# Rescheduling of the combine/store table (with a separate table for the last early image) and of the expert turn/down stages, with their two PSUM banks exchanged

A Trainium2 kernel in raw Bass, reviewed for correctness before it was run.

## The reference

~~~python
import numpy as np
import jax
import jax.numpy as jnp
def _softmax(x, axis=-1):
    return jax.nn.softmax(x, axis=axis)
def _gelu(x):
    return jax.nn.gelu(x, approximate=True)
def _silu(x):
    return jax.nn.silu(x)
def _sigmoid(x):
    return jax.nn.sigmoid(x)
def _layernorm(x, axis=-1, eps=1e-05):
    m = jnp.mean(x, axis=axis, keepdims=True)
    v = jnp.var(x, axis=axis, keepdims=True)
    return (x - m) / jnp.sqrt(v + eps)
def _scatter_add(tgt, idx, src, axis=0):
    return tgt.at[idx].add(src)
def _segment_sum(src, seg, n):
    return jax.ops.segment_sum(src, seg, n)
kernel_name = 'mk_conv_attn_hybrid_d2_conv_nchw256_r4_57004c'
def setup_inputs(seed: int=0):
    np.random.seed(seed)
    _w = jnp.asarray
    def _rec_inputs():
        import jax
        import jax.numpy as jnp
        _gk = jax.random.key(seed)
        x = -0.0002023 + 1 * jax.random.normal(jax.random.fold_in(_gk, 1), (8, 64, 56, 56), jnp.float32)
        return x
    x = _rec_inputs()
    def _L0_conv_setup():
        import jax, jax.numpy as jnp
        import numpy as np
        KH, KW = (3, 3)
        PAD = 1
        STRIDE = 1
        IN_CH, OUT_CH = (64, 64)
        SPARSITY = 0.9
        key = jax.random.key(seed)
        kx, kw, km = jax.random.split(key, 3)
        x = jax.random.normal(kx, (8, IN_CH, 56, 56), dtype=jnp.float32)
        in_feats = IN_CH * KH * KW
        w_dense = jax.random.normal(kw, (OUT_CH, in_feats), dtype=jnp.float32) * 0.05
        mask = (jax.random.uniform(km, (OUT_CH, in_feats)) > SPARSITY).astype(jnp.float32)
        weight = w_dense * mask
        return {'x': x, 'weight': weight}
    _L0_conv_all = _L0_conv_setup()
    _L0_conv_in = {k: v for k, v in _L0_conv_all.items() if k in ('weight',)}
    del _L0_conv_all
    def _L1_attn_setup():
        import jax, jax.numpy as jnp
        import numpy as np
        B, S, D = (4, 1024, 64)
        key = jax.random.key(seed)
        ks = jax.random.split(key, 7)
        s = 1.0 / np.sqrt(D)
        return {'x': jax.random.normal(ks[0], (B, S, D), dtype=jnp.float32), 'Wq': jax.random.normal(ks[1], (D, D), dtype=jnp.float32) * s, 'bq': jax.random.normal(ks[2], (D,), dtype=jnp.float32) * s, 'Wk': jax.random.normal(ks[3], (D, D), dtype=jnp.float32) * s, 'bk': jax.random.normal(ks[4], (D,), dtype=jnp.float32) * s, 'Wv': jax.random.normal(ks[5], (D, D), dtype=jnp.float32) * s, 'bv': jax.random.normal(ks[6], (D,), dtype=jnp.float32) * s}
    _L1_attn_all = _L1_attn_setup()
    _L1_attn_in = {k: v for k, v in _L1_attn_all.items() if k in ('Wq', 'bq', 'Wk', 'bk', 'Wv', 'bv')}
    del _L1_attn_all
    def _L1_ffn_setup():
        import jax, jax.numpy as jnp
        import numpy as np
        D_MODEL = 64
        N_EXPERTS = 16
        HIDDEN = 128
        SCALE = 0.02
        key = jax.random.key(seed)
        ks = jax.random.split(key, 5)
        x = jax.random.normal(ks[0], (4, 2048, D_MODEL), dtype=jnp.float32)
        gate_w = jax.random.normal(ks[1], (D_MODEL, N_EXPERTS), dtype=jnp.float32) * SCALE
        gate_b = jnp.zeros((N_EXPERTS,), dtype=jnp.float32)
        w1 = jax.random.normal(ks[2], (N_EXPERTS, D_MODEL, HIDDEN), dtype=jnp.float32) * SCALE
        w2 = jax.random.normal(ks[3], (N_EXPERTS, D_MODEL, HIDDEN), dtype=jnp.float32) * SCALE
        w3 = jax.random.normal(ks[4], (N_EXPERTS, HIDDEN, D_MODEL), dtype=jnp.float32) * SCALE
        return {'x': x, 'gate_w': gate_w, 'gate_b': gate_b, 'w1': w1, 'w2': w2, 'w3': w3}
    _L1_ffn_all = _L1_ffn_setup()
    _L1_ffn_in = {k: v for k, v in _L1_ffn_all.items() if k in ('gate_w', 'gate_b', 'w1', 'w2', 'w3')}
    del _L1_ffn_all
    return {'x': x, 'L0_conv_weight': _L0_conv_in['weight'], 'L1_attn_Wq': _L1_attn_in['Wq'], 'L1_attn_bq': _L1_attn_in['bq'], 'L1_attn_Wk': _L1_attn_in['Wk'], 'L1_attn_bk': _L1_attn_in['bk'], 'L1_attn_Wv': _L1_attn_in['Wv'], 'L1_attn_bv': _L1_attn_in['bv'], 'L1_ffn_gate_w': _L1_ffn_in['gate_w'], 'L1_ffn_gate_b': _L1_ffn_in['gate_b'], 'L1_ffn_w1': _L1_ffn_in['w1'], 'L1_ffn_w2': _L1_ffn_in['w2'], 'L1_ffn_w3': _L1_ffn_in['w3']}
def reference(x, L0_conv_weight, L1_attn_Wq, L1_attn_bq, L1_attn_Wk, L1_attn_bk, L1_attn_Wv, L1_attn_bv, L1_ffn_gate_w, L1_ffn_gate_b, L1_ffn_w1, L1_ffn_w2, L1_ffn_w3):
    import jax
    import jax.numpy as jnp
    def _L0_conv_ref(x, weight):
        import jax, jax.numpy as jnp
        import numpy as np
        KH, KW = (3, 3)
        PAD = 1
        STRIDE = 1
        IN_CH, OUT_CH = (64, 64)
        SPARSITY = 0.9
        patches = jax.lax.conv_general_dilated_patches(x, filter_shape=(KH, KW), window_strides=(STRIDE, STRIDE), padding=((PAD, PAD), (PAD, PAD)))
        B, F, Ho, Wo = patches.shape
        out = jnp.einsum('of,bfp->bop', weight, patches.reshape(B, F, Ho * Wo))
        return out.reshape(B, weight.shape[0], Ho, Wo)
    def _L1_attn_ref(x, Wq, bq, Wk, bk, Wv, bv):
        import jax, jax.numpy as jnp
        import numpy as np
        B, S, D = (4, 1024, 64)
        q = jnp.einsum('bsd,ed->bse', x, Wq) + bq
        k = jnp.einsum('bsd,ed->bse', x, Wk) + bk
        v = jnp.einsum('bsd,ed->bse', x, Wv) + bv
        scale = 1.0 / jnp.sqrt(jnp.float32(x.shape[-1]))
        scores = jnp.einsum('bqd,bkd->bqk', q, k) * scale
        attn = jax.nn.softmax(scores, axis=-1)
        return jnp.einsum('bqk,bkd->bqd', attn, v)
    def _L1_ffn_ref(x, gate_w, gate_b, w1, w2, w3):
        import jax, jax.numpy as jnp
        import numpy as np
        D_MODEL = 64
        N_EXPERTS = 16
        HIDDEN = 128
        SCALE = 0.02
        n_experts = w1.shape[0]
        logits = jnp.einsum('bsd,de->bse', x, gate_w) + gate_b
        probs = jax.nn.softmax(logits, axis=-1)
        top_probs, top_idx = jax.lax.top_k(probs, 2)
        top_probs = top_probs / jnp.sum(top_probs, axis=-1, keepdims=True)
        dispatch = jnp.sum(jax.nn.one_hot(top_idx, n_experts, dtype=x.dtype) * top_probs[..., None], axis=-2)
        h1 = jnp.einsum('bsd,edh->bseh', x, w1)
        h2 = jnp.einsum('bsd,edh->bseh', x, w2)
        hidden = jax.nn.silu(h1) * h2
        expert_out = jnp.einsum('bseh,eho->bseo', hidden, w3)
        return jnp.einsum('bseo,bse->bso', expert_out, dispatch)
    def _gn(v, G=32, eps=1e-05):
        B_, C_, H_, W_ = v.shape
        g = v.reshape(B_, G, C_ // G, H_, W_)
        m = jnp.mean(g, axis=(2, 3, 4), keepdims=True)
        s = jnp.var(g, axis=(2, 3, 4), keepdims=True)
        return ((g - m) / jnp.sqrt(s + eps)).reshape(v.shape)
    def _ln_c(v, eps=1e-06):
        m = jnp.mean(v, axis=1, keepdims=True)
        s = jnp.var(v, axis=1, keepdims=True)
        return (v - m) / jnp.sqrt(s + eps)
    def _ln_t(v, eps=1e-05):
        m = jnp.mean(v, axis=-1, keepdims=True)
        s = jnp.var(v, axis=-1, keepdims=True)
        return (v - m) / jnp.sqrt(s + eps)
    def _to_tokens(v):
        B_, C_, H_, W_ = v.shape
        return v.reshape(B_, C_, H_ * W_).transpose(0, 2, 1)
    def _from_tokens(t, like):
        B_, C_, H_, W_ = like.shape
        return t.transpose(0, 2, 1).reshape(B_, C_, H_, W_)
    x = x + _L0_conv_ref(_gn(x), L0_conv_weight)
    t = _to_tokens(x)
    t = t + _L1_attn_ref(_ln_t(t), L1_attn_Wq, L1_attn_bq, L1_attn_Wk, L1_attn_bk, L1_attn_Wv, L1_attn_bv)
    t = t + _L1_ffn_ref(_ln_t(t), L1_ffn_gate_w, L1_ffn_gate_b, L1_ffn_w1, L1_ffn_w2, L1_ffn_w3)
    x = _from_tokens(t, x)
    return x
_drawn_inputs = setup_inputs
def setup_inputs(seed=0):
    import zlib
    import numpy as np
    out = dict(_drawn_inputs(seed))
    spreads = {'L1_ffn_gate_b': (0.0, 0.8)}
    factors = {'L1_attn_bq': 3.664,
     'L1_attn_bk': 8.0,
     'L1_ffn_gate_w': 8.0,
     'L1_ffn_w1': 8.0,
     'L1_ffn_w2': 8.0,
     'L1_ffn_w3': 8.0}
    for name, (base, spread) in spreads.items():
        noise = np.random.default_rng([zlib.crc32(name.encode()), seed]).standard_normal(out[name].shape)
        drawn = base * np.exp(spread * noise) if base else spread * noise
        out[name] = jnp.asarray(drawn.astype(out[name].dtype))
    for name, factor in factors.items():
        out[name] = (out[name] * factor).astype(out[name].dtype)
    return out
~~~

## The kernel before

This version passed the check below.

Parts that the change does not touch are left out, as marked.

~~~python
import concourse.bass as bass
from concourse import mybir
from contextlib import ExitStack
f32 = mybir.dt.float32
f32r = mybir.dt.float32r
i32 = mybir.dt.int32
u32 = mybir.dt.uint32
ALU = mybir.AluOpType
ACT = mybir.ActivationFunctionType
AX = mybir.AxisListType
BATCHES, CHANNELS, SIDE = 8, 64, 56
TOKENS = SIDE * SIDE
ROWS = 8
CHUNK = ROWS * SIDE
CHUNKS = TOKENS // CHUNK
ALL = BATCHES * CHUNKS
TILE = 112
PER = CHUNK // TILE
TILES = TOKENS // TILE
PAD = SIDE + 2
TAPS = 9
KERNEL = 3
EXPERTS, HIDDEN, TOP = 16, 128, 2
SLOTS = 128
SORTED_MOST = TOP * TOKENS // SLOTS + EXPERTS - 1
SLICE = -(-SORTED_MOST // CHUNKS)
PAIRS = SLICE // 2
SORTED_TILES = SLICE * CHUNKS
DIGIT = EXPERTS.bit_length() - 1
LAST_PAIRS = -(-(SORTED_MOST - SLICE * (CHUNKS - 1)) // 2)
ALL_PAIRS = PAIRS * (CHUNKS - 1) + LAST_PAIRS
FX_PARTS = ((0, 3), (3, PAIRS))
OCOLS = CHANNELS + 1
GN_EPS, LN_EPS = 1e-5, 1e-5
ONE = 1
ROWS_MOVED = 16 * TOP * PER
assert SLICE % 2 == 0 and TOKENS % CHUNK == 0 and 0 < LAST_PAIRS <= FX_PARTS[0][1]
LAG = {"pre": -CHUNKS, "post": 1, "experts": CHUNKS + 4}
SCATTERS = ((0,), (1, 2), (3, 4), (5, 6), (), (), ())
ROW, ROWS_AT = 3, (8, 13, 18, 23)
COMBINES = {5: (0, 1), 6: (2, 3), 8: (4, 5), 9: (6,)}
COMBINE_AT, COMBINED_AT = (0, 18, 21), (2, 21, 23)
LATE = ALL + 5
LATE_CHUNK = ALL - 2 * CHUNKS
LAST = LATE + 2 * CHUNKS - 1
STEPS = [(0, "pre", "normed"), (1, "pre", "conv"), (2, "pre", "convolved"), (3, "pre", "tokens"),
         (4, "post", "attended"), (4, "post", "residual"), (6, "post", "norm2a"), (7, "post", "norm2b"), (8, "post", "apply2"),
         (9, "stats", "stats"), (10, "post", "turned2"), (10, "pre", "norm1a"), (11, "post", "gate"), (11, "pre", "norm1b"),
         (12, "post", "logits"), (13, "stats", "mean"), (13, "stats", "deviation"), (14, "stats", "variance"), (14, "stats", "scale"),
         (14, "pre", "apply1"), (15, "post", "picked"), (16, "pre", "turned"), (16, "post", "compared"), (16, "post", "gate_exp"),
         (17, "post", "gates")]
EXPERT_STEPS = sorted(
    (3 + 4 * g + at, order, name, g) for g in range(PAIRS) for at, order, name in
    ((0, 1, "fx"), (1, 3, "hidden"), (2, 4, "gated"), (3, 0, "turn"), (4, 2, "down")))
QUERIES = 3
TOKS = CHUNKS + 2
KEYS = slice(1, CHANNELS)
MAXIMA = (1, 2, 2, 2) + 15 * (1,) + (2, 2, 2)
MAXIMA_ROUTING = (2, 2, 2, 2, 1, 2, 1, 1, 1, 2, 1, 1, 1, 2) + 7 * (1,)
MAX_TO = 22
GROUP = 4
Z_AFTER = 2
PROBS = 7
KEY_TILES = -(-TOKENS // 128)
GIVING = TILES - KEY_TILES
OWN = PER - GIVING
GIVEN = 128 - TILE
FILLED = GIVING * TILE // GIVEN
LAST_GROUP = KEY_TILES // GROUP * GROUP - GROUP
assert sum(MAXIMA) == TILES and sum(MAXIMA_ROUTING) == TILES
assert 0 < GIVING < PER and FILLED <= KEY_TILES - OWN
SHIFT = 23
def wait_apart(engine, sem, value):
# ... lines 74 to 84 left out
class At:
    def __init__(self, u, c):
        self.u, self.c, self.static = u, c, isinstance(c, int)
        self.n = CHUNKS * u + c
        self.attends = 0 <= u < BATCHES
        self.ahead = self.attends and not (u == BATCHES - 1 and self.static and c == CHUNKS - 1)
        self.asks = self.attends and self.n + 2 < ALL
        self.ask_at = 18 if c else 17
        self.next_u = u + 1 if self.static and c == CHUNKS - 1 else u
        self.next_c = 0 if self.static and c == CHUNKS - 1 else c + 1
    def index(self, stage):
        return min(max(self.n - LAG[stage], 0), ALL)
    def active(self, stage):
        if stage == "stats":
            return 0 <= self.u + 2 < BATCHES
        return 0 <= self.n - LAG[stage] < ALL
    def scatters(self):
        return [CHUNKS * (self.u - 1) + c for c in SCATTERS[self.c]] if 0 <= self.u - 1 < BATCHES else []
    def combines(self):
        if self.n >= LATE:
            return [(2, ALL - 2 * CHUNKS + self.n - LATE)] if self.n <= LAST else []
        image, place = (self.u - 3, self.c + CHUNKS) if self.c < 3 else (self.u - 2, self.c)
        chunks = COMBINES[place] if place in COMBINES and 0 <= image < BATCHES - 2 else ()
        return [(slot + 2 - len(chunks), CHUNKS * image + c) for slot, c in enumerate(chunks)]
    def steps(self):
        return 2 * KEY_TILES if self.n == ALL else KEY_TILES
    def moves(self):
        out = [("scatter", m, j) for m in self.scatters() for j in range(PER)]
        back = [("gather", k, j) for _, k in At(*divmod(self.n + 1, CHUNKS)).combines() for j in range(PER)]
        return out + back if self.c else back + out
    def stores(self):
        if self.attends:
            return [self] if self.active("experts") else []
        if self.n >= ALL + LAG["experts"]:
            return []
        turn = ALL + LAG["experts"] - CHUNKS
        ends = self.n in (turn - 1, ALL + LAG["experts"] - 1)
        first = self.n if self.n in (ALL, turn) else self.n - 1
        return [At(*divmod(n, CHUNKS)) for n in range(first, self.n + ends) if ALL <= n < ALL + LAG["experts"]]
    def combined_before(self):
        return sum(len(At(*divmod(n, CHUNKS)).combines()) for n in range(self.n))
    def batch(self, stage):
        return (self.n - LAG[stage]) // CHUNKS
    def pair_count(self):
        return LAST_PAIRS if self.static and self.chunk("experts") == CHUNKS - 1 else PAIRS
    def pairs_before(self):
        index = self.index("experts")
        return index // CHUNKS * ALL_PAIRS + index % CHUNKS * PAIRS
    def chunk(self, stage):
        return self.index(stage) - CHUNKS * self.batch(stage)
def alone_pairs(at):
    turn = ALL + LAG["experts"] - CHUNKS
    bodies = range(ALL, turn) if at.n < turn else range(turn, ALL + LAG["experts"])
    return [(mine, pair) for mine in (At(*divmod(n, CHUNKS)) for n in bodies) for pair in range(mine.pair_count())]
def expert_steps(at):
    if at.attends:
        return [(i, name, at, pair) for i, _, name, pair in EXPERT_STEPS
                if at.active("experts") and pair < at.pair_count()]
    if not at.active("experts"):
        return []
    steps, pairs = [], alone_pairs(at)
    here = [k for k, (mine, _) in enumerate(pairs) if mine.n == at.n]
    if here[-1] == len(pairs) - 1:
        here += [len(pairs) + k for k in range(3)]
    for place, k in enumerate(here):
        for name, behind in (("fx", 0), ("hidden", 1), ("gated", 1), ("down", 3), ("turn", 2)):
            if 0 <= k - behind < len(pairs):
# ... lines 152 to 156 left out
FIRST = At(-2, CHUNKS - 1)
LEADS = [At(-1, c) for c in range(CHUNKS)]
ZEROS_AT = (1, 2, 3, 4)
def build(nc, x, conv_w, wq, bq, wk, bk, wv, bv, gate_w, gate_b, w1, w2, w3, out):
    def scratch(name, shape):
        return nc.dram_tensor(name, shape, f32, kind="Internal").ap()
# ... lines 163 to 168 left out
    with ctx:
        def sb(name, shape, dt=f32):
            return ctx.enter_context(nc.sbuf_tensor(name, shape, dt))
        def pb(name, shape, dt=f32):
            return ctx.enter_context(nc.psum_tensor(name, shape, dt))
# ... lines 174 to 268 left out
        started = ctx.enter_context(nc.semaphore("started"))
# ... lines 270 to 281 left out
        s = {n: ctx.enter_context(nc.semaphore(n)) for n in names}
# ... lines 283 to 304 left out
        def _(sp):
# ... lines 306 to 320 left out
            def load_halo(b, c, count):
                wait_apart(sp, s["xconv_ready"], ONE + count)
                for half in range(2):
                    rows = halo(At(b - 1, c), half)
# ... lines 325 to 331 left out
            def load_slice(at, part):
# ... lines 333 to 337 left out
                if active and first < count:
# ... lines 339 to 341 left out
                    if at.active("experts"):
                        wait_apart(sp, s["fx_t_done"], ONE + at.pairs_before() + min(last, at.pair_count()))
                    last = min(last, count)
                    sp.dma_start(fx[:, 2 * first:2 * last, :, :].rearrange("p t a c -> p t (a c)"),
                                 sorted_x[b % 2][bass.ds((c * SLICE + 2 * first) * SLOTS, 2 * (last - first) * SLOTS)]
                                 .rearrange("(t p) c -> p t c", p=SLOTS)).then_inc((s["fx_a_in"], s["fx_b_in"])[part], 16)
            def load_stats(at):
                n = at.n + 2 * CHUNKS
# ... lines 350 to 359 left out
            def give(at):
                wait_apart(sp, s["xn_ready"], ONE + at.index("pre") + 1)
                for q in range(TILE // GIVEN):
                    sp.dma_start(v_s[at.batch("pre") % 2][TILE:128, q:FILLED:TILE // GIVEN, :],
                                 v_give[q * GIVEN:(q + 1) * GIVEN, :, :]).then_inc(s["given"], 16)
            def store_experts(at):
                for mine in at.stores():
                    e, b, many = mine.index("experts"), mine.batch("experts"), 2 * mine.pair_count()
                    wait_apart(sp, s["fy_ready"], ONE + mine.pairs_before() + mine.pair_count())
                    if b >= 2:
                        for parity in range(2):
                            wait_apart(sp, s[f"gathered{parity}"], moved((b - 1) * CHUNKS, parity))
                    sp.dma_start(sorted_y[b % 2][bass.ds(mine.chunk("experts") * (SLICE * SLOTS), many * SLOTS)]
                                 .rearrange("(t p) c -> p t c", p=SLOTS), fy[e % 2][:, 0:many, :]).then_inc(s[f"fy_out{e % 2}"], 16)
            def store_out(k):
                wait_apart(sp, s["out_ready"], ONE + k + 1)
                sp.dma_start(out_v[k // CHUNKS, :, cols(k % CHUNKS)], out_s[:]).then_inc(s["stored"], 16)
            def body(at, following=None):
                if at.active("stats"):
                    load_stats(at)
                for _, k in at.combines():
                    if k >= LATE_CHUNK + 2:
                        continue
# ... lines 383 to 386 left out
                if at.active("post"):
                    r = at.index("post")
                    wait_apart(sp, s["o_used"], ONE + r + 1)
                    sp.dma_start(kept[bass.ds(r, 1)].rearrange("a p c -> (a p) c"),
                                 t_now[:].rearrange("p a c -> p (a c)")).then_inc(s["t_out_dma"], 16)
                if at.active("pre") and following is not None:
                    b, c = following
                    load_halo(b, c, at.index("pre") + 1)
                if at.active("pre") and at.c == CHUNKS - 1:
                    give(at)
                if 0 <= at.n < EXPERTS // 2:
                    load_expert_weights(at.n)
                if not at.attends:
                    store_experts(at)
                load_slice(at, 0)
                for place, k in at.combines():
                    if place == 0:
                        store_out(k)
                load_slice(at, 1)
                for place, k in at.combines():
                    if place == 1:
                        store_out(k)
                if at.attends:
                    store_experts(at)
            load_halo(0, 0, 0)
            sp.wait_ge(s["stats_done"], ONE + CHUNKS)
            sp.dma_start(w3s[:], w3.rearrange("e h c -> h e c")).then_inc(s["w3_in"], 16)
            load_stats(LEADS[0])
            for at, nxt in zip(LEADS, LEADS[1:] + [At(0, 0)]):
                load_halo(nxt.u + 1, nxt.c, at.index("pre") + 1)
                if nxt.u < 0:
                    load_stats(nxt)
            give(LEADS[-1])
            for n in range(LAST + 1):
                at, nxt = [At(*divmod(m, CHUNKS)) for m in (n, n + 1)]
                body(at, (nxt.u + 1, nxt.c) if nxt.u + 1 < BATCHES else None)
            sp.wait_ge(s["stored"], ONE + 16 * ALL)
        @block.gpsimd
        def _(pool):
            g = nc.gpsimd
            for n in names:
                if n not in ("zeroed", "scattered0", "scattered1", "gathered0", "gathered1"):
                    g.sem_inc(s[n], 1)
            g.sem_inc(started, 1)
# ... lines 431 to 491 left out
            def gather(k, j):
# ... lines 493 to 496 left out
                for m in range(TOP):
                    g.indirect_dma_start(
                        out=got[k % 2][m][:, j, :], out_offset=None, in_=sorted_y[b % 2],
                        in_offset=bass.IndirectOffsetOnAxis(ap=slot[:, b % 4, m, tile:tile + 1], axis=0)).then_inc(s[f"gathered{k % 2}"], 16)
            def gather_waits(k, b):
                for parity in range(2):
# ... lines 503 to 506 left out
            def norm1(at):
                wait_apart(pool, s["ln_link"], ONE + (at.index("pre") + 1) * 6)
                g.tensor_tensor(ln_s[:, 3, :], ln_s[:, 2, :], minus_half[0:TILE, :], ALU.pow).then_inc(s["ln_rstd"], 1)
            def norm2(at):
# ... lines 511 to 515 left out
            def body(at):
# ... lines 517 to 523 left out
                for place, (kind, chunk, j) in enumerate(at.moves()):
                    if later and place == later and at.active("pre"):
                        norm1(at)
                    if place % ROW == 0 and at.attends:
                        wait_apart(pool, s["s_done"], ONE + at.n * KEY_TILES + ROWS_AT[place // ROW])
                    if kind == "scatter":
                        scatter(chunk, j)
# ... lines 531 to 543 left out
        def _(act):
            a = nc.scalar
            act.wait_ge(started, 1)
            def normed(at):
                n = at.index("pre")
                act.wait_ge(s["gn_scale_ready"], ONE + at.batch("pre") + 1)
                act.wait_ge(s["xh_in"], ONE + (n + 1) * 64)
                act.wait_ge(s["conv_done"], ONE + n)
# ... lines 552 to 565 left out
            def turned(at):
                n = at.index("pre")
                act.wait_ge(s["xt_done"], ONE + n + 1)
                for first, last, to in keys_of(at.batch("pre") % 2, at.c):
                    done = a.activation(to, ps_y[:, first:last].rearrange("p (t k) -> p t k", k=to.shape[2]), ACT.Copy)
                done.then_inc(s["k_ready"], 1)
            def turned2(at):
                r = at.index("post")
                act.wait_ge(s["r_t_done"], ONE + r + 1)
                act.wait_ge(s["logit_done"], ONE + r)
                a.activation(xn2T[:], ps_y[:, 0:CHUNK], ACT.Copy).then_inc(s["r_t_ready"], 1)
            def gate_exp(at):
                r = at.index("post")
# ... lines 579 to 581 left out
            def combined(k):
                act.wait_ge(s["c_t_done"], ONE + k + 1)
                act.wait_ge(s["stored"], ONE + k * 16)
                a.activation(out_s[:], ps_y[0:CHANNELS, 0:CHUNK], ACT.Copy).then_inc(s["out_ready"], 1)
                if k >= LATE_CHUNK:
                    wait_apart(act, s["out_ready"], ONE + k + 1)
                    act.dma_start(out_v[k // CHUNKS, :, cols(k % CHUNKS)], out_s[:]).then_inc(s["stored"], 16)
                    if k + 2 < ALL:
                        wait_apart(act, s["c_ready"], ONE + k + 1)
                        act.dma_start(tc[k % 2][:].rearrange("p a c -> p (a c)"),
                                      kept[bass.ds(k + 2, 1)].rearrange("a p c -> (a p) c")).then_inc(s[f"tc_in{k % 2}"], 16)
            def expert(at, name, pair):
                f = at.pairs_before() + pair
                if name == "fx":
                    act.wait_ge(s["fx_t_done"], ONE + f + 1)
                    act.wait_ge(s["h_done"], ONE + f)
                    a.activation(fxT[:], ps_z[:, 0:2 * SLOTS], ACT.Copy).then_inc(s["fxT_ready"], 1)
                elif name == "hidden":
                    act.wait_ge(s["h_done"], ONE + f + 1)
                    act.wait_ge(s["hid_ready"], ONE + f)
                    a.activation(th[:], (ps_x if at.attends else ps_s[f % 2])[:].rearrange("p (t m h) -> p t m h", t=2, m=2)[:, :, 0, :],
                                 ACT.Tanh, scale=0.5).then_inc(s["th_ready"], 1)
                elif name == "turn":
                    act.wait_ge(s["ht_done"], ONE + f + 1)
                    act.wait_ge(s["y_done"], ONE + f)
                    a.activation(hidT[:], (ps_z if at.attends else ps_m[0])[:, 0:2 * SLOTS], ACT.Copy).then_inc(s["ht_ready"], 1)
                elif name == "down":
                    act.wait_ge(s["y_done"], ONE + f + 1)
                    if pair == 0:
                        act.wait_ge(s[f"fy_out{at.index('experts') % 2}"], ONE + at.index("experts") // 2 * 16)
                    a.activation(fy[at.index("experts") % 2][:, 2 * pair:2 * pair + 2, :],
                                 (ps_x if at.attends else ps_m[1])[:, 0:2 * CHANNELS].rearrange("p (t c) -> p t c", c=CHANNELS),
                                 ACT.Copy, scale=0.5).then_inc(s["fy_ready"], 1)
            events = {"normed": normed, "tokens": tokens, "turned": turned,
                      "turned2": turned2, "gate_exp": gate_exp}
            def next_queries(n):
                act.wait_ge(s["q_done"], ONE + n + 1)
                a.activation(q_a[:, bass.ds(n % QUERIES, 1), :].rearrange("p a c -> p (a c)"), ps_y[:, 0:CHUNK], ACT.Copy)\
                    .then_inc(s["qa_ready"], 1)
            def next_shift(n):
                wait_apart(act, s["shiftT_done"], ONE + n + 1)
                a.activation(q_a[0:1, bass.ds(n % QUERIES, 1), :].rearrange("p a c -> p (a c)"), ps_y[0:1, 0:CHUNK], ACT.Copy)\
                    .then_inc(s["shift_ready"], 1)
            def body(at):
                experts = expert_steps(at)
                for i in range(at.steps()):
                    if at.attends:
                        act.wait_ge(s["s_done"], ONE + at.n * KEY_TILES + (i + 1))
                        a.activation(prob[(at.n * KEY_TILES + i) % PROBS][:], ps_s[(at.n * KEY_TILES + i) % 2][:, 0:CHUNK], ACT.Exp).then_inc(s["p_ready"], 1)
                    if i == Z_AFTER and at.active("post"):
                        act.wait_ge(s["pv_done"], ONE + (at.index("post") + 1) * KEY_TILES)
                        act.wait_ge(s["outp_done"], ONE + at.index("post"))
                        a.activation(z_s[:], ps_o[:, 0:CHUNK], ACT.Copy).then_inc(s["z_ready"], 1)
                    for step, stage, name in STEPS:
                        if step == i and name in events and at.active(stage):
                            events[name](at)
                    for place, k in at.combines():
                        if i == COMBINED_AT[place]:
                            combined(k)
                    for step, name, mine, pair in experts:
                        if step == i:
                            expert(mine, name, pair)
                    if i == at.ask_at and at.asks:
                        next_queries(at.n + 2)
                    if i == SHIFT and at.ahead:
                        next_shift(at.n + 1)
            for place in range(CHUNKS + 1):
                if place < CHUNKS:
                    normed(LEADS[place])
                if place >= 1:
# ... lines 652 to 659 left out
        def _(dve):
# ... lines 661 to 664 left out
            def expert_weights(pair):
                dve.wait_ge(s["w12_in"], ONE + (pair + 1) * 4 * 16)
                for m, raw in enumerate((th, up)):
                    hi, lo = [part[:, bass.ds(pair * 2, 2), m * HIDDEN:(m + 1) * HIDDEN] for part in w12]
                    v.tensor_copy(hi, raw[:]).then_inc(s["w12_link"], 1)
# ... lines 670 to 716 left out
            def conv(at):
# ... lines 718 to 720 left out
                v.tensor_tensor(x_conv[:], ps_z[:, 0:CHUNK // 2], x_now[:], ALU.add)\
                    .then_inc(s["xconv_ready"], 1)
            def norm1a(at):
                n = at.index("pre")
# ... lines 725 to 728 left out
            def apply1(at):
# ... lines 730 to 734 left out
                else:
                    parts = [(slice(0, OWN), v_s[p][0:TILE, KEY_TILES - OWN:KEY_TILES, KEYS]),
                             (slice(OWN, PER), v_give[:, :, KEYS])]
                    dve.wait_ge(s["given"], ONE + at.batch("pre") * (TILE // GIVEN) * 16)
                for here, token in parts:
                    last = v.tensor_tensor(token, ln_c[:, here, KEYS], ln_s[:, 3, here].unsqueeze(2)
# ... lines 741 to 755 left out
            def reduces(n, which):
                for m in which:
                    dve.wait_ge(s["max_done"], ONE + n * TILES + (m + 1))
                    v.tensor_reduce(max_part[:, m % PER, m // PER:m // PER + 1],
                                    ps_m[m % 2][0:TILE, 0:CHUNK], AX.X, ALU.max).then_inc(s["max_red"], 1)
            def max_total(n):
                dve.wait_ge(s["max_red"], ONE + (n + 1) * TILES)
# ... lines 763 to 853 left out
            def route_slots(b, link):
                v.tensor_copy(slot[:, b % 4, :, :], slot_f[:]).then_inc(s["slots_ready"], 1)
                dve.wait_ge(s["slots_ready"], ONE + b + 1)
            def route_experts(b, link, part):
# ... lines 858 to 871 left out
            def expert(at, name, pair):
                f = at.pairs_before() + pair
                if name == "gated":
                    dve.wait_ge(s["th_ready"], ONE + f + 1)
                    both = (ps_x if at.attends else ps_s[f % 2])[:].rearrange("p (t m h) -> p t m h", t=2, m=2)
                    v.scalar_tensor_tensor(out=up[:], in0=th[:], scalar=1.0, in1=both[:, :, 0, :],
                                           op0=ALU.add, op1=ALU.mult).then_inc(s["f_link"], 1)
                    dve.wait_ge(s["f_link"], ONE + f + 1)
                    dve.wait_ge(s["ht_done"], ONE + f)
                    v.tensor_tensor(hid[:], up[:], both[:, :, 1, :], ALU.mult).then_inc(s["hid_ready"], 1)
            def combine(k):
                b, c = divmod(k, CHUNKS)
# ... lines 884 to 899 left out
            def body(at):
                routes = at.c == 0 and at.active("post")
                b = at.batch("post")
                codes_at = {4: 0, 5: 1, 9: 2, 13: 3, 17: 4} if at.c == 3 and 0 <= at.u - 1 < BATCHES else {}
                done = 0
                codes_link = Link(dve, s["rt_link"], (at.u - 1) * 25 + 12)
                link = Link(dve, s["rt_link"], b * 25)
                experts = expert_steps(at)
                for i in range(at.steps()):
                    if at.ahead:
                        reach = max_reach(at, i)
                        reduces(at.n + 1, range(done, reach))
                        done = reach
                    for step, stage, name in STEPS:
                        if step == i and name in events and at.active(stage):
                            events[name](at)
                    for place, k in at.combines():
                        if i == COMBINE_AT[place]:
                            combine(k)
                    for step, name, mine, pair in experts:
                        if step == i:
                            expert(mine, name, pair)
                    if i in codes_at:
                        route_experts(at.u - 1, codes_link, codes_at[i])
                    if i == 3 and 1 <= at.n <= EXPERTS // 2:
                        expert_weights(at.n - 1)
                    if i == at.ask_at + 1 and at.asks:
                        next_queries(at.n + 2)
                    if i == MAX_TO and at.ahead:
                        max_total(at.n + 1)
# ... lines 930 to 942 left out
                    if routes and i == 24:
                        route_slots(b, link)
                assert not routes or link.count == 12, link.count
            stats(FIRST)
            deviation(0)
# ... lines 948 to 962 left out
            dve.wait_ge(s["wt_done"], ONE + 1)
            v.tensor_copy(wT[:].rearrange("p g k c -> p (g k c)"), ps_x[:, 0:6 * CHANNELS]).then_inc(s["wt_ready"], 1)
            dve.wait_ge(s["qk_prod_done"], ONE + 1)
            v.tensor_copy(w_out[:, 0:CHANNELS], ps_y[:, 128:128 + CHANNELS])
# ... lines 967 to 994 left out
        def _(pe):
# ... lines 996 to 1033 left out
            def weigh(n, u, first):
# ... lines 1035 to 1037 left out
                for i in range(first, KEY_TILES if first == LAST_GROUP else first + GROUP):
                    pe.wait_ge(s["p_ready"], ONE + n * KEY_TILES + (i + 1))
                    side = 64 * (i % 2)
                    t.matmul(ps_o[side:side + CHANNELS, 0:CHUNK], v_s[u % 2][:, i, :], prob[(n * KEY_TILES + i) % PROBS][:],
                             start=(i < 2), stop=(i >= KEY_TILES - 2)).then_inc(s["pv_done"], 1)
            class Bank:
                def __init__(self):
                    self.readers = []
                def take(self, *readers):
                    for name, count in self.readers:
                        wait_apart(pe, s[name], ONE + count)
# ... lines 1049 to 1064 left out
            def tokens(at):
                n = at.index("pre")
                bank_y.take(("tok_ready", n + 1))
                wait_apart(pe, s["xconv_ready"], ONE + n + 1)
                for j in range(2):
                    last = t.transpose(ps_y[0:TILE, j * 128:(j + 1) * 128], x_conv[:, j * TILE:(j + 1) * TILE], ident[:])
# ... lines 1071 to 1127 left out
            def route_total(b):
                bank_y.take(("total_ready", b + 1))
                pe.wait_ge(s["picks_ready"], ONE + b + 1)
                t.matmul(ps_y[0:TILE, 0:EXPERTS * TILES], ones[:], flat_picks, start=True, stop=True).then_inc(s["total_done"], 1)
            def route_rank(b):
                bank_y.take(("rank_ready", b + 1))
                t.matmul(ps_y[0:TILE, 0:EXPERTS * TILES], before[:], flat_picks, start=True, stop=True).then_inc(s["rank_done"], 1)
            picked = {}
            def expert(at, name, pair):
                f = at.pairs_before() + pair
                if name == "fx":
                    if pair == FX_PARTS[0][0]:
                        pe.wait_ge(s["fx_a_in"], ONE + (at.index("experts") + 1) * 16)
                    if pair == FX_PARTS[1][0]:
                        pe.wait_ge(s["fx_b_in"], ONE + (at.batch("experts") * (CHUNKS - 1) + at.chunk("experts") + 1) * 16)
                    if pair == 0:
                        pe.wait_ge(s["w3_in"], ONE + 16)
                        pe.wait_ge(s["experts_ready"], ONE + at.batch("experts") + 1)
                    bank_z.take(("fxT_ready", f + 1))
                    for j in range(2):
                        last = t.transpose(ps_z[:, j * SLOTS:(j + 1) * SLOTS],
                                           fx[:, 2 * pair + j, :, :].rearrange("p a b -> p (a b)"), ident[:])
                    last.then_inc(s["fx_t_done"], 1)
                    for part, (first, last) in enumerate(FX_PARTS):
                        if pair == first:
                            code = pe.value_load(
                                codes[0:1, at.batch("experts") % 4, bass.ds(at.chunk("experts"), 1), part:part + 1]
                                .rearrange("p a b -> p (a b)"), min_val=0, max_val=EXPERTS ** (2 * (last - first)) - 1)
                            for j in range(2 * (last - first)):
                                picked[2 * (f - pair + first) + j] = (code >> (j * DIGIT)) & (EXPERTS - 1)
                elif name == "hidden":
                    (bank_x if at.attends else bank_h[f % 2]).take(("hid_ready", f + 1))
                    pe.wait_ge(s["fxT_ready"], ONE + f + 1)
                    for j in range(2):
                        for part in range(2):
                            last = t.matmul((ps_x if at.attends else ps_s[f % 2])[:, j * 2 * HIDDEN:(j + 1) * 2 * HIDDEN], fxT[:, j * SLOTS:(j + 1) * SLOTS],
                                            w12[part][:, bass.ds(picked[2 * f + j], 1), :].rearrange("p a b -> p (a b)"),
                                            start=(part == 0), stop=(part == 1))
                    last.then_inc(s["h_done"], 1)
                elif name == "turn":
                    (bank_z if at.attends else bank_turn).take(("ht_ready", f + 1))
                    pe.wait_ge(s["hid_ready"], ONE + f + 1)
                    for j in range(2):
                        last = t.transpose((ps_z if at.attends else ps_m[0])[:, j * SLOTS:(j + 1) * SLOTS], hid[:, j, :],
                                           ident[:])
                    last.then_inc(s["ht_done"], 1)
                elif name == "down":
                    (bank_x if at.attends else bank_down).take(("fy_ready", f + 1))
                    pe.wait_ge(s["ht_ready"], ONE + f + 1)
                    for j in range(2):
                        last = t.matmul((ps_x if at.attends else ps_m[1])[:, j * CHANNELS:(j + 1) * CHANNELS], hidT[:, j * SLOTS:(j + 1) * SLOTS],
                                        w3s[:, bass.ds(picked[2 * f + j], 1), :].rearrange("p a b -> p (a b)"),
                                        start=True, stop=True)
                    last.then_inc(s["y_done"], 1)
            events = {"conv": conv, "tokens": tokens, "turned": turned,
                      "attended": attended, "turned2": turned2, "gate": gate, "mean": mean,
                      "variance": variance}
            def body(at):
                pre, post = (at.index(n) for n in ("pre", "post"))
                if at.n <= ALL:
                    bank_x.readers = [("fy_ready", at.pairs_before())]
                    bank_z.readers = [("ht_ready", at.pairs_before()), ("xconv_ready", pre)]
                if at.n == ALL:
                    for bank in bank_h:
                        bank.readers = [("p_ready", ALL * KEY_TILES)]
                    for bank in (bank_turn, bank_down):
                        bank.readers = [("max_red", ALL * TILES)]
                bank_y.readers = [] if at.attends and at.c else \
                    [("k_ready", pre), ("logit_used", post), ("out_ready", at.combined_before()),
                     ("rank_ready", min(max(at.u - (at.c == 0), 0), BATCHES)),
                     ("gn_var_ready", min(max(at.u + 2, 0), BATCHES))]
                routes = at.static and at.c == 0 and at.active("post")
                done = 0
                experts = expert_steps(at)
                for i in range(at.steps()):
                    if at.attends:
                        scores(at, i)
                    reach = max_reach(at, i)
                    if at.ahead:
                        maxima(at.n + 1, at.next_u, range(done, min(done + 1, reach)))
                    first = i - 1 - GROUP
                    if i % GROUP == 1 and first >= 0 and at.attends:
                        weigh(at.n, at.u, first)
                    if i == 1 and at.active("post"):
                        weigh(at.index("post"), at.batch("post"), LAST_GROUP)
                    if at.ahead:
                        maxima(at.n + 1, at.next_u, range(min(done + 1, reach), reach))
                        done = reach
                    if i == at.ask_at and at.asks:
                        queries(at.n + 2, *divmod(at.n + 2, CHUNKS))
                    for step, stage, name in STEPS:
                        if step == i and name in events and at.active(stage):
                            events[name](at)
                    for place, k in at.combines():
                        if i == COMBINED_AT[place]:
                            combined(k)
                    for step, name, mine, pair in experts:
                        if step == i:
                            expert(mine, name, pair)
                    if i == SHIFT and at.ahead:
                        bank_y.take()
                        shift(at.n + 1)
                    if routes and i == 19:
                        route_total(at.batch("post"))
                    if routes and i == 20:
                        route_rank(at.batch("post"))
            mean(FIRST)
            variance(FIRST)
            bank_y.take()
            twice = tok[0:CHANNELS].rearrange("p t c -> p (t c)")
            pe.wait_ge(s["aug_ready"], ONE + 1)
# ... lines 1239 to 1243 left out
            for m in range(6):
                last = t.transpose(ps_x[:, m * CHANNELS:(m + 1) * CHANNELS], twice[:, m * 128:(m + 1) * 128],
                                   ident[0:CHANNELS, 0:CHANNELS])
            last.then_inc(s["wt_done"], 1)
# ... lines 1248 to 1269 left out
INPUTS = ["x", "L0_conv_weight", "L1_attn_Wq", "L1_attn_bq", "L1_attn_Wk", "L1_attn_bk", "L1_attn_Wv", "L1_attn_bv",
          "L1_ffn_gate_w", "L1_ffn_gate_b", "L1_ffn_w1", "L1_ffn_w2", "L1_ffn_w3"]
def kernel(**inputs):
# ... lines 1273 to 1277 left out
    for name in INPUTS:
        a = np.ascontiguousarray(inputs[name])
        arrays[f"in_{name}"] = a
        args.append(nc.dram_tensor(f"in_{name}", a.shape, mybir.dt.from_np(a.dtype), kind="ExternalInput").ap())
    args.append(nc.dram_tensor("out_x", (BATCHES, CHANNELS, SIDE, SIDE), f32, kind="ExternalOutput").ap())
# ... lines 1283 to 1285 left out
~~~

## The change

The change spreads the expert-output combines more evenly over the bodies, at most one per body except where two fit, and lets image 5 finish sooner through `COMBINES_LAST`, including two combines in the long body `n == ALL`. In the attention bodies the expert `turn` and `down` stages move one step later, so that their producers have more slack. `turn` now shares `ps_x` with `hidden`, and `down` shares `ps_z` with `fx`. The bank reader lists, the activation sources and the store order on the sync queue follow the new schedule.

~~~diff
--- before.py
+++ after.py
@@ -37,9 +37,10 @@
 assert SLICE % 2 == 0 and TOKENS % CHUNK == 0 and 0 < LAST_PAIRS <= FX_PARTS[0][1]
 LAG = {"pre": -CHUNKS, "post": 1, "experts": CHUNKS + 4}
 SCATTERS = ((0,), (1, 2), (3, 4), (5, 6), (), (), ())
 ROW, ROWS_AT = 3, (8, 13, 18, 23)
-COMBINES = {5: (0, 1), 6: (2, 3), 8: (4, 5), 9: (6,)}
+COMBINES = {5: (0, 1), 6: (2,), 8: (3, 4), 9: (5,), 10: (6,)}
+COMBINES_LAST = {5: (0, 1), 6: (2, 3), 7: (4, 5), 8: (6,)}
 COMBINE_AT, COMBINED_AT = (0, 18, 21), (2, 21, 23)
 LATE = ALL + 5
 LATE_CHUNK = ALL - 2 * CHUNKS
 LAST = LATE + 2 * CHUNKS - 1
@@ -50,9 +51,9 @@
          (14, "pre", "apply1"), (15, "post", "picked"), (16, "pre", "turned"), (16, "post", "compared"), (16, "post", "gate_exp"),
          (17, "post", "gates")]
 EXPERT_STEPS = sorted(
     (3 + 4 * g + at, order, name, g) for g in range(PAIRS) for at, order, name in
-    ((0, 1, "fx"), (1, 3, "hidden"), (2, 4, "gated"), (3, 0, "turn"), (4, 2, "down")))
+    ((0, 1, "fx"), (1, 3, "hidden"), (2, 4, "gated"), (4, 0, "turn"), (5, 2, "down")))
 QUERIES = 3
 TOKS = CHUNKS + 2
 KEYS = slice(1, CHANNELS)
 MAXIMA = (1, 2, 2, 2) + 15 * (1,) + (2, 2, 2)
@@ -102,11 +103,20 @@
         return [CHUNKS * (self.u - 1) + c for c in SCATTERS[self.c]] if 0 <= self.u - 1 < BATCHES else []
     def combines(self):
         if self.n >= LATE:
             return [(2, ALL - 2 * CHUNKS + self.n - LATE)] if self.n <= LAST else []
-        image, place = (self.u - 3, self.c + CHUNKS) if self.c < 3 else (self.u - 2, self.c)
-        chunks = COMBINES[place] if place in COMBINES and 0 <= image < BATCHES - 2 else ()
-        return [(slot + 2 - len(chunks), CHUNKS * image + c) for slot, c in enumerate(chunks)]
+        chunks = ()
+        for image, place in ((self.u - 3, self.c + CHUNKS), (self.u - 2, self.c)):
+            table = COMBINES_LAST if image == BATCHES - 3 else COMBINES
+            if place in table and 0 <= image < BATCHES - 2:
+                chunks = table[place]
+                break
+        first = 0 if self.n > ALL else 2 - len(chunks)
+        return [(first + slot, CHUNKS * image + c) for slot, c in enumerate(chunks)]
+    def combine_at(self, place):
+        return KEY_TILES if self.n == ALL and place == 1 else COMBINE_AT[place]
+    def combined_at(self, place):
+        return KEY_TILES + 2 if self.n == ALL and place == 1 else COMBINED_AT[place]
     def steps(self):
         return 2 * KEY_TILES if self.n == ALL else KEY_TILES
     def moves(self):
         out = [("scatter", m, j) for m in self.scatters() for j in range(PER)]
@@ -395,17 +405,20 @@
                 if at.active("pre") and at.c == CHUNKS - 1:
                     give(at)
                 if 0 <= at.n < EXPERTS // 2:
                     load_expert_weights(at.n)
+                early = at.combines() if at.n == ALL else []
+                for place, k in early:
+                    store_out(k)
                 if not at.attends:
                     store_experts(at)
                 load_slice(at, 0)
                 for place, k in at.combines():
-                    if place == 0:
+                    if place == 0 and not early:
                         store_out(k)
                 load_slice(at, 1)
                 for place, k in at.combines():
-                    if place == 1:
+                    if place == 1 and not early:
                         store_out(k)
                 if at.attends:
                     store_experts(at)
             load_halo(0, 0, 0)
@@ -603,15 +616,15 @@
                                  ACT.Tanh, scale=0.5).then_inc(s["th_ready"], 1)
                 elif name == "turn":
                     act.wait_ge(s["ht_done"], ONE + f + 1)
                     act.wait_ge(s["y_done"], ONE + f)
-                    a.activation(hidT[:], (ps_z if at.attends else ps_m[0])[:, 0:2 * SLOTS], ACT.Copy).then_inc(s["ht_ready"], 1)
+                    a.activation(hidT[:], (ps_x if at.attends else ps_m[0])[:, 0:2 * SLOTS], ACT.Copy).then_inc(s["ht_ready"], 1)
                 elif name == "down":
                     act.wait_ge(s["y_done"], ONE + f + 1)
                     if pair == 0:
                         act.wait_ge(s[f"fy_out{at.index('experts') % 2}"], ONE + at.index("experts") // 2 * 16)
                     a.activation(fy[at.index("experts") % 2][:, 2 * pair:2 * pair + 2, :],
-                                 (ps_x if at.attends else ps_m[1])[:, 0:2 * CHANNELS].rearrange("p (t c) -> p t c", c=CHANNELS),
+                                 (ps_z if at.attends else ps_m[1])[:, 0:2 * CHANNELS].rearrange("p (t c) -> p t c", c=CHANNELS),
                                  ACT.Copy, scale=0.5).then_inc(s["fy_ready"], 1)
             events = {"normed": normed, "tokens": tokens, "turned": turned,
                       "turned2": turned2, "gate_exp": gate_exp}
             def next_queries(n):
@@ -635,9 +648,9 @@
                     for step, stage, name in STEPS:
                         if step == i and name in events and at.active(stage):
                             events[name](at)
                     for place, k in at.combines():
-                        if i == COMBINED_AT[place]:
+                        if i == at.combined_at(place):
                             combined(k)
                     for step, name, mine, pair in experts:
                         if step == i:
                             expert(mine, name, pair)
@@ -913,9 +926,9 @@
                     for step, stage, name in STEPS:
                         if step == i and name in events and at.active(stage):
                             events[name](at)
                     for place, k in at.combines():
-                        if i == COMBINE_AT[place]:
+                        if i == at.combine_at(place):
                             combine(k)
                     for step, name, mine, pair in experts:
                         if step == i:
                             expert(mine, name, pair)
@@ -1164,19 +1177,19 @@
                                             w12[part][:, bass.ds(picked[2 * f + j], 1), :].rearrange("p a b -> p (a b)"),
                                             start=(part == 0), stop=(part == 1))
                     last.then_inc(s["h_done"], 1)
                 elif name == "turn":
-                    (bank_z if at.attends else bank_turn).take(("ht_ready", f + 1))
+                    (bank_x if at.attends else bank_turn).take(("ht_ready", f + 1))
                     pe.wait_ge(s["hid_ready"], ONE + f + 1)
                     for j in range(2):
-                        last = t.transpose((ps_z if at.attends else ps_m[0])[:, j * SLOTS:(j + 1) * SLOTS], hid[:, j, :],
+                        last = t.transpose((ps_x if at.attends else ps_m[0])[:, j * SLOTS:(j + 1) * SLOTS], hid[:, j, :],
                                            ident[:])
                     last.then_inc(s["ht_done"], 1)
                 elif name == "down":
-                    (bank_x if at.attends else bank_down).take(("fy_ready", f + 1))
+                    (bank_z if at.attends else bank_down).take(("fy_ready", f + 1))
                     pe.wait_ge(s["ht_ready"], ONE + f + 1)
                     for j in range(2):
-                        last = t.matmul((ps_x if at.attends else ps_m[1])[:, j * CHANNELS:(j + 1) * CHANNELS], hidT[:, j * SLOTS:(j + 1) * SLOTS],
+                        last = t.matmul((ps_z if at.attends else ps_m[1])[:, j * CHANNELS:(j + 1) * CHANNELS], hidT[:, j * SLOTS:(j + 1) * SLOTS],
                                         w3s[:, bass.ds(picked[2 * f + j], 1), :].rearrange("p a b -> p (a b)"),
                                         start=True, stop=True)
                     last.then_inc(s["y_done"], 1)
             events = {"conv": conv, "tokens": tokens, "turned": turned,
@@ -1184,10 +1197,10 @@
                       "variance": variance}
             def body(at):
                 pre, post = (at.index(n) for n in ("pre", "post"))
                 if at.n <= ALL:
-                    bank_x.readers = [("fy_ready", at.pairs_before())]
-                    bank_z.readers = [("ht_ready", at.pairs_before()), ("xconv_ready", pre)]
+                    bank_x.readers = [("ht_ready", at.pairs_before())]
+                    bank_z.readers = [("fy_ready", at.pairs_before()), ("xconv_ready", pre)]
                 if at.n == ALL:
                     for bank in bank_h:
                         bank.readers = [("p_ready", ALL * KEY_TILES)]
                     for bank in (bank_turn, bank_down):
@@ -1218,9 +1231,9 @@
                     for step, stage, name in STEPS:
                         if step == i and name in events and at.active(stage):
                             events[name](at)
                     for place, k in at.combines():
-                        if i == COMBINED_AT[place]:
+                        if i == at.combined_at(place):
                             combined(k)
                     for step, name, mine, pair in experts:
                         if step == i:
                             expert(mine, name, pair)
~~~

## The check

The check is the build for the chip, then a run in the instruction-level simulator with its race detector on. The run must end, and the outputs must be finite and agree with the reference within bounds. The ways it can end:

A. it passes
B. a data race: two accesses to the same memory (SBUF, PSUM or DRAM) that nothing orders, a PSUM bank conflict among them
C. a semaphore race: a wait that different increments can meet, or an increment or clear that is not ordered with a wait and can change what the wait sees
D. deadlock or hang: instructions wait on each other for ever, whether the build finds the cycle, the simulator stops, or the run times out
E. NaN or inf turns up in an output or on the way
F. wrong values: finite, but they differ from the reference by more than the check allows
G. a read of memory that was never written or still holds another tile's data, or an access out of bounds
H. the build refuses the kernel: no space, an operand or instruction that the hardware rules do not allow, or a check of the builder such as low-precision accumulation
I. the chip stops the program with an error

## The review, before the run

Numbers: CHUNKS 7, ALL 56, KEY_TILES 25, PAIRS 5, LAST_PAIRS 2, LATE 61.

**Banks ps_x and ps_z.** For pair g the steps are fx 3+4g, hidden 4+4g, gated 5+4g, turn 7+4g, down 8+4g. The last down is at step 24, inside 25 steps, so nothing of body 55 spills into the alone bodies.
- `ps_x`: `hidden` leaves reader `hid_ready`. `turn` takes the bank on that count, after both DVE reads, and leaves `ht_ready`. The next `hidden` waits for it.
- `ps_z`: order is fx g+1 (step 7+4g), then down g (step 8+4g), then fx g+2. `down` waits `fxT_ready` of f+2, which ACT gives at step 7+4g. The next `fx` or `conv` waits `fy_ready`.
- The lists reset at a body start are exchanged to match: `bank_x.readers = [("ht_ready", ...)]` and `bank_z.readers = [("fy_ready", ...), ("xconv_ready", pre)]`.
- ACT sources, PE destinations and `take` calls are all exchanged; no side is left on the old bank. DVE `both` still reads `ps_x`, where `hidden` still writes.

**Order between engines.** At 7+4g PE and ACT both do turn g, then fx g+1. At 8+4g both do down g, then hidden g+1. No ACT wait at step s needs PE work from a later step. `hidT` is guarded by `y_done >= f`, `hid` by `ht_done >= f`, `fxT` by `h_done`. In step 23 turn 4 precedes shift on both engines.

**Expert registers.** `down` for pair 2 already ran after the `value_load` at pair 3's `fx` (both step 15, fx first). It still does, so no new lifetime appears.

**Combine table.** Images 0 to 4 use c=5 (0,1), c=6 (2), then c=1 (3,4), c=2 (5), c=3 (6). Image 5 uses n=54 (0,1), 55 (2,3), 56 (4,5), 57 (6). Every k occurs once and in rising order. The two candidate pairs in the loop never both match. Late chunks still start with 42 at n=61.

**Pool moves.** The count is 12 at c=0, 1 and 2, 8 at c=3 and 4, and 4 at c=5. `ROWS_AT[place // ROW]` therefore reaches index 3 at most. Body 55 now has 8 gathers. Gather 40 should need combine 38 at step 18 of that body, but `pre` is inactive there, and body 54 already ran the same pattern.

**sorted_y reuse.** The first store of image b is at body 7(b+1)+4 (for b = 7, in body 61) and waits `moved((b - 1) * CHUNKS, parity)`. The last gather of image b-2 is now in pool body 7(b+1)+2 (for b = 7, in body 56), still earlier.

**Gate age.** Chunk 3 is now combined 18 bodies after its post stage at step 0, which equals chunk 0's old maximum, so a ring sized for chunk 0 still holds it.

**Body 56.** Combine 39 runs at steps 0/2 and combine 40 at 25/27 of 50. `bank_y.take` at 27 waits `rank_ready`, which DVE produces during routing before step 25. SP sends store 39 after `o_used` (step 4), so ACT's `stored` wait for 40 is met. Store 40 comes before `load_slice`, which feeds only body 57, so body 56 does not need it. `store_experts` is empty at n=56. Body 57 resets `bank_y` with `out_ready` 41, which matches `combined_before`.

**bank_y in attention bodies with c != 0.** `readers = []` relies on `shift` at 23 taking the bank. The new combine in c=3 is transposed at 21, so that `take` waits for its `out_ready`. Body 55 has no shift, but body 56 resets the list with `out_ready` 39.

**PSUM bits, shapes, numerics.** `hidden` opens each half with `start`; `down` and the transposes do not accumulate. By the Trainium skill's "PSUM — Partial Sum Buffer" page a starting matmul clears bits and not data, so sharing a bank in time is safe. Both tensors are wide enough, and the arithmetic is unchanged.

Least trusted: the pool body's left-out `later` logic, now with 4 moves at c=5. Bodies with 4 moves already existed (u=1 and 2, c=0, `pre` active). After that comes SP's blocking order in body 56.

A 0.86, B 0.04, C 0.01, D 0.06, E 0.005, F 0.015, G 0.005, H 0.005, I 0.00

Forecast: A

## The result

The version passed the check. It also gave the right result on a Trainium2 chip.

## An earlier try

An earlier version of this change deadlocked:

~~~text
DeadlockException: Deadlock detected!
simulate(): machine quiescent with 7 timeline(s) still parked — deadlock:
  core 0 I-13105: parked on SemWait { wait: SyncWait { sync_type: semaphore, id: 203, ant_name: Some("stored"), wait_mode: sem_ge_imm, wait_value: Some(641), wait_reg: None }, receive_overhead_ns: 8 }
  core 0 I-13107: parked on DeviceAcquire { device: Engine { engine: Activation, component: WAIT_STAGE }, role: OTHER, parts: DeviceParts { mask: 65535, mode: 0 } }
  core 0 I-1841: parked on SemWait { wait: SyncWait { sync_type: semaphore, id: 183, ant_name: Some("fx_t_done"), wait_mode: sem_ge_imm, wait_value: Some(211), wait_reg: None }, receive_overhead_ns: 0 }
  core 0 I-23712: parked on SemWait { wait: SyncWait { sync_type: semaphore, id: 186, ant_name: Some("th_ready"), wait_mode: sem_ge_imm, wait_value: Some(209), wait_reg: None }, receive_overhead_ns: 7 }
  core 0 I-23714: parked on DeviceAcquire { device: Engine { engine: DVE, component: WAIT_STAGE }, role: OTHER, parts: DeviceParts { mask: 65535, mode: 0 } }
[cut]
~~~

From that version to this one:

~~~diff
--- before.py
+++ after.py
@@ -104,19 +104,20 @@
     def combines(self):
         if self.n >= LATE:
             return [(2, ALL - 2 * CHUNKS + self.n - LATE)] if self.n <= LAST else []
         chunks = ()
         for image, place in ((self.u - 3, self.c + CHUNKS), (self.u - 2, self.c)):
             table = COMBINES_LAST if image == BATCHES - 3 else COMBINES
             if place in table and 0 <= image < BATCHES - 2:
                 chunks = table[place]
                 break
-        return [(slot + 2 - len(chunks), CHUNKS * image + c) for slot, c in enumerate(chunks)]
+        first = 0 if self.n > ALL else 2 - len(chunks)
+        return [(first + slot, CHUNKS * image + c) for slot, c in enumerate(chunks)]
     def combine_at(self, place):
         return KEY_TILES if self.n == ALL and place == 1 else COMBINE_AT[place]
     def combined_at(self, place):
         return KEY_TILES + 2 if self.n == ALL and place == 1 else COMBINED_AT[place]
     def steps(self):
         return 2 * KEY_TILES if self.n == ALL else KEY_TILES
     def moves(self):
         out = [("scatter", m, j) for m in self.scatters() for j in range(PER)]
         back = [("gather", k, j) for _, k in At(*divmod(self.n + 1, CHUNKS)).combines() for j in range(PER)]
@@ -399,27 +400,30 @@
                     sp.dma_start(kept[bass.ds(r, 1)].rearrange("a p c -> (a p) c"),
                                  t_now[:].rearrange("p a c -> p (a c)")).then_inc(s["t_out_dma"], 16)
                 if at.active("pre") and following is not None:
                     b, c = following
                     load_halo(b, c, at.index("pre") + 1)
                 if at.active("pre") and at.c == CHUNKS - 1:
                     give(at)
                 if 0 <= at.n < EXPERTS // 2:
                     load_expert_weights(at.n)
+                early = at.combines() if at.n == ALL else []
+                for place, k in early:
+                    store_out(k)
                 if not at.attends:
                     store_experts(at)
                 load_slice(at, 0)
                 for place, k in at.combines():
-                    if place == 0:
+                    if place == 0 and not early:
                         store_out(k)
                 load_slice(at, 1)
                 for place, k in at.combines():
-                    if place == 1:
+                    if place == 1 and not early:
                         store_out(k)
                 if at.attends:
                     store_experts(at)
             load_halo(0, 0, 0)
             sp.wait_ge(s["stats_done"], ONE + CHUNKS)
             sp.dma_start(w3s[:], w3.rearrange("e h c -> h e c")).then_inc(s["w3_in"], 16)
             load_stats(LEADS[0])
             for at, nxt in zip(LEADS, LEADS[1:] + [At(0, 0)]):
                 load_halo(nxt.u + 1, nxt.c, at.index("pre") + 1)
~~~

## Which parts matter

Each of these was run through the same check:

- the change without its part at lines 403 to 607 (from `if place == 0:`) of the kernel before: failed with a data race ("PsumBankConflict: PSUM bank conflict (core 0): Activation READ(ps_z) and the earlier PE WRITE(ps_z) both use PSUM bank 7, partitions 0-31, and nothing orders them: the earlier instruction is PE instruction #1804 and engine Activation is only synchronized with PE instructions through #1802. Two engines may not access one 2048-byte PSUM bank within the same 32-partition quadrant at the same time, reads included and whether or not their bytes overlap (here partitions 0-127 on PE and 0-127 on Activation): the bank is one single-ported RAM per partition and t")

## Why

**Banks `ps_x` and `ps_z`.** Four places must agree on the bank of each of the two moved stages: PE's destination, PE's `take`, ACT's source and the list at the body start. For `turn`, PE takes `bank_x` after `hid_ready`, writes `ps_x` and signals `ht_done`; ACT reads `(ps_x if at.attends else ps_m[0])` and raises `ht_ready`, which the next `hidden` waits for. For `down`, PE writes `ps_z` after the `fxT_ready` of the pair ahead (for a body's last pair, after the `fy_ready` of the pair before), and the next `fx` or `conv` waits for `fy_ready`.

The run without lines 403 to 607 decides one of these. That part holds ACT's new `hidT` source and the two `not early` guards. Without it ACT reads `ps_z` in `turn` while PE transposes into `ps_x`. ACT's waits then cover the wrong bank, because `ht_done` says nothing about a later transpose into `ps_z`. In step 7+4g PE does turn g and then `fx` g+1 into `ps_z`, which fits the report that ACT is synchronized through #1802 and the write is #1804. The run stopped at the bank conflict, so it says nothing about the guards. By the code, without them body 56 would call `store_out` twice for chunks 39 and 40 and raise `stored` too far (not run alone).

Leaving `bank_z.readers` on `ht_ready` would also be a slip. The last user of `ps_z` in a five-pair body is `down` at step 24, so `ht_ready` would not cover ACT's `fy` copy (not run).

**SP's order in body 56.** The earlier try decides this place. ACT is parked on `stored` 641 = 1 + 16·40, which is `combined(40)`. In body 56, at step 27, that stands before the expert copies of the later steps. The `fx_t_done` wait of 211 fits SP's `load_slice(at, 0)`: the experts index is 45, `pairs_before()` is 6·32 + 15 = 207, plus 3 plus `ONE`. ACT's `fx` for f = 209 has the same value, but ACT is parked earlier.

In that version `load_slice(at, 0)` stood before `store_out(39)` on SP. So SP waited for PE's third `fx` of body 56. PE needs ACT's `fxT` copies to free `ps_z`. ACT stood ahead of those copies, waiting for store 39, which SP issues only after `load_slice`. DVE's `th_ready` 209 = 1 + 208, the tanh of pair 207, agrees: ACT had not yet done the body's first `hidden`.

Now `early` sends stores 39 and 40 before `load_slice`. Store 39's own wait is for ACT's step 2, and store 40's for step 27. The slice feeds body 57, so body 56 does not need it.

The other edit, `first = 0 if self.n > ALL`, does not touch body 56, because 56 > 56 is false. It moves chunk 41 in body 57 from steps 18/21 to 0/2. By the code it cannot have cured this deadlock.

**Combine order.** Image 5 uses bodies 54 (35, 36), 55 (37, 38), 56 (39, 40) and 57 (41). Every k comes once and in rising order, as the `stored` and `out_ready` counts require.

**Not settled.** No run shows whether the `first` edit is needed, or whether the later steps and the bank exchange are needed for correctness. PE's parked line and the step placement of the experts in body 56 are not shown. That PE waited on `fxT_ready` is inferred from `bank_z.take`.

## On a chip

The check was one run in the simulator with its race detector on. The Trainium skill's "PSUM — Partial Sum Buffer" page says the chip does not stall a bank conflict but raises an error and may return wrong data, so a wait missing there would matter. Here the result states that this version also gave the right result on a Trainium2 chip; nothing shown covers repeated runs or other timings.

## The review in hindsight

The forecast of A was right. Two steps decided it.

The first was the check that "no side is left on the old bank", made over ACT sources, PE destinations and `take` calls. The run with ACT's `hidT` source put back failed with a PSUM bank conflict on `ps_z`, so this was a real condition.

The second was the paragraph on body 56: "SP sends store 39 after `o_used` (step 4), so ACT's `stored` wait for 40 is met. Store 40 comes before `load_slice`, which feeds only body 57, so body 56 does not need it." That is the cycle in which the earlier try hung, and the review closed it by SP's code order.

The review ranked SP's order in body 56 only second among the doubtful places, behind the pool's left-out `later` logic. The evidence shows the SP order was the place that had broken. Its remark that no ACT wait needs PE work from a later step covers only two engines; the cycle ran through SP as well, and the body 56 paragraph is what covers it.

## What to carry to other kernels

When a stage is moved to another PSUM bank, check the writer, the reader on the other engine, the `take` and any list reset at a loop start together; one reader left on the old bank can be a bank conflict, as it was here, or a read of the wrong data. When two outputs share one buffer in one loop body, find where the DMA queue sends the first store, and check that nothing ahead of it on that queue waits, directly or through another engine, for work the blocked engine does later. A semaphore value in a deadlock dump can often be turned back into the chunk and body by the code's own arithmetic.
